# A change to a kernel

A Trainium2 kernel in raw Bass. Each change is traced through the code before it is run; then its result is given, and at the end why.

## The inputs

From the reference program:

~~~python
kernel_name = 'mk_gnn_preln_d1_gnn_r8_ab0a2d'
~~~

The reference program's inputs, by name, type and shape:

~~~text
x: float32 [6250, 256]
src: int32 [106250]
dst: int32 [106250]
edge_attr_32: float32 [106250, 32]
L0_gnn_ntm_w: float32 [128, 256]
L0_gnn_ntm_b: float32 [128]
L0_gnn_rtm_w: float32 [128, 32]
L0_gnn_rtm_b: float32 [128]
L0_gnn_norm_g: float32 [128]
L0_gnn_norm_b: float32 [128]
L0_gnn_l1_w: float32 [128, 384]
L0_gnn_l1_b: float32 [128]
L0_gnn_ln_g: float32 [128]
L0_gnn_ln_b: float32 [128]
L0_gnn_l2_w: float32 [128, 128]
L0_gnn_l2_b: float32 [128]
L0_gnn_mtn_w: float32 [256, 128]
~~~

## The kernel

This version passes the check below. Parts that the changes do not touch are left out, as marked.

~~~python
from contextlib import ExitStack
import concourse.bass as bass
from concourse import mybir
ALU = mybir.AluOpType
ACT = mybir.ActivationFunctionType
F32 = mybir.dt.float32
BF16 = mybir.dt.bfloat16
I32 = mybir.dt.int32
U32 = mybir.dt.uint32
P = 128
EPS = 1e-5
NODES, HID, FEAT, RBF = 6250, 256, 128, 32
EDGES = 106250
CT = 4
# ... lines 15 to 20 left out
X_RING = 4
LAG_STATS, LAG_RELU, LAG_TRANSPOSE, LAG_Y, LAG_PQ, LAG_SCALE = range(6)
STEPS = CHUNKS + LAG_SCALE
GT = 8
HALF = GT // 2
GROUP = GT * P
PAIRS = -(-EDGES // (2 * GROUP))
GROUPS = 2 * PAIRS
EDGE_TILES = GROUPS * GT
PAD_EDGES = EDGE_TILES * P
REAL_TILES = -(-EDGES // P)
assert EDGE_TILES - HALF < REAL_TILES
HEAD_PAIRS, TAIL_PAIRS = 2, 2
assert PAIRS % 2 == 0 and (PAIRS - HEAD_PAIRS - TAIL_PAIRS) % 2 == 0
WIN = 80
RBF_ROW = 96
TABLE_ROWS = 6400
WINDOWS = -(-NODES // WIN)
# ... lines 39 to 45 stand in the diff
PLACES = {(6 * k + p, place): (work, 4 * k + i) for k in range(len(VIRTUAL)) for work, i, p, place in PART_PLACES}
RELU_PAIRS = {6 * k + p: 4 * k + i for k in range(len(VIRTUAL)) for i, p in enumerate((0, 1, 2, 4))}
assert NODES + WIN <= TABLE_ROWS and WINDOWS * WIN <= TABLE_ROWS
RSQRT_MAGIC = 0x5F3759DF
NT_STEPS = 12
# ... lines 51 to 56 left out
def bass_gnn_layer(nc, x, src, dst, rbf_t, ntm_w, ntm_b, rtm_w, rtm_b, norm_g, norm_b,
                   l1_w, l1_b, ln_g, ln_b, l2_w, l2_b, mtn_w, out):
    with ExitStack() as ctx:
# ... lines 60 to 63 left out
        def sem(name):
            return ctx.enter_context(nc.semaphore(name))
# ... lines 66 to 83 left out
        mtn_t, l2_t = ml_t[:, 0:HID], ml_t[:, HID:HID + FEAT]
# ... lines 85 to 108 left out
        acc = sb("acc", [P, TABLE_ROWS])
        win_sum = sb("win_sum", [P, 2, WIN])
        gath = sb("gath", [P, 2, 2, GT, FEAT])
        onehot = sb("onehot", [P, 4, GT, WIN])
# ... lines 113 to 115 left out
        ssum = sb("ssum", [P, 2, 3 * GT])
        nt = sb("nt", [P, 3, 3 * GT])
        gel = sb("gel", [P, 2, GT, FEAT])
        acc_u = sb("acc_u", [P, 2, UNIT])
        x_u = sb("x_u", [UNIT, 4, HID])
        out_u = sb("out_u", [UNIT, 4, HID])
# ... lines 122 to 132 left out
        ysq_s = gath[:, 1, 1, :, :].rearrange("p t f -> p (t f)").rearrange("p (s n) -> p s n", s=2)
        pre_ps = psum("pre_ps", [P, 2, GROUP])
        oht_ps = psum("oht_ps", [P, GROUP])
# ... lines 136 to 142 stand in the diff
        ss_ps = agg_ps[:, 1, :]
        win_ps = agg_ps[:, 0, 0:4 * WIN].rearrange("p (s n) -> p s n", s=2)
        iota, lng_ps, lnb_ps = agg_ps[:, 1, 0:WIN], agg_ps[:, 1, P:2 * P], agg_ps[:, 1, 2 * P:3 * P]
        ntm_ps, ntm_b_ps = agg_ps[:, 1, 0:HID], agg_ps[:, 0, 0:1]
# ... lines 147 to 190 left out
        gathered = [[[sem(f"gathered{s}{h}{a}") for a in range(2)] for h in range(2)] for s in range(2)]
        gather_turn = sem("gather_turn")
        sum_ready = sem("sum_ready")
        ssum_ready = sem("ssum_ready")
        nt_step = sem("nt_step")
        norm_step = sem("norm_step")
        z_ready = sem("z_ready")
        gelu_ready = sem("gelu_ready")
        agg_ready = sem("agg_ready")
        sums_copied = sem("sums_copied")
        msg_ready = sem("msg_ready")
        agg_added = sem("agg_added")
        diag_ready = sem("diag_ready")
# ... lines 204 to 208 left out
        x_v_in = [sem(f"x_v_in{k}") for k in range(len(VIRTUAL))]
# ... lines 210 to 214 left out
        v_ht = sem("v_ht")
        v_y = sem("v_y")
        v_yc = sem("v_yc")
        v_p = sem("v_p")
        v_copied = sem("v_copied")
# ... lines 220 to 222 left out
        win_step = sem("win_step")
        clear_turn = sem("clear_turn")
        pass_begun = sem("pass_begun")
# ... lines 226 to 232 stand in the diff
        o_out = [[sem(f"o_out{s}{again}") for s in range(4)] for again in range(2)]
        def slot_loaded(n, slot):
            return 16 * ((n - slot) // 2 + 1) if isinstance(n, int) else 8 * (n - slot) + 16
        def rows_of(u):
            return min(UNIT, NODES - UNIT * u) if isinstance(u, int) else UNIT
        def later(n, least):
            return not isinstance(n, int) or n >= least
        def own_slot(u):
            return u % 2 if u < UNITS - 2 else 2 + u % 2
        def slot_turn(u, slot):
            return slot_loaded(u, slot) if slot < 2 else 16
        def load_x_unit(sp, u, slot, again):
            if slot < 2 and later(u, 2):
                sp.wait_ge(fin_ready[again], u - 1)
            n = rows_of(u)
            sp.dma_start(x_u[0:n, slot, :], x[bass.ds(u * UNIT, n), :]).then_inc(x_u_in[again][slot], 16)
        def store_unit(sp, u, slot, again):
# ... lines 250 to 277 stand in the diff
                unit(u, u)
            with eng.Fori(0, UNITS // 2 - 2) as i:
                for j in range(2):
                    unit(2 * i + (2 + j), j)
            for u in range(UNITS - 2, UNITS):
                unit(u, u % 2)
        def gathered_by(g, results):
# ... lines 285 to 305 stand in the diff
        def pass_sync(sp, results=False):
            def loads(g, h, warm):
                start = sp.value_load(base[0:1, bass.ds(g, 1)], min_val=0, max_val=NODES)
                if warm:
                    sp.wait_ge(pre_ready, g - 1)
                sp.dma_start(edge_t[RBF_ROW:P, h, :], rbf_t[:, bass.ds(g * GROUP, GROUP)])\
# ... lines 312 to 318 stand in the diff
                    if not first:
                        for h in range(2):
                            for a in range(2):
                                sp.wait_ge(gathered[1 - par][h][a], HALF * slot_loaded(p - 1, 1 - par))
                    sources(sp, p + 1, 1 - par)
                if results and later(p, UNIT_LAG):
                    load_x_unit(sp, p - UNIT_LAG, 1 - par, 0)
                if results and later(p, UNIT_LAG + 2):
# ... lines 327 to 333 stand in the diff
                load_x_unit(sp, UNITS - UNIT_LAG, own_slot(UNITS - UNIT_LAG), 0)
# ... lines 335 to 341 stand in the diff
                    g = 2 * p + h
                    if results and g in VIRTUAL:
                        continue
                    if warm:
# ... lines 346 to 360 stand in the diff
            def one_hot(g, slot, reused):
                if reused:
                    dve.wait_ge(agg_ready, g - 3)
# ... lines 364 to 368 left out
            def window_start(g):
                return dve.value_load(base[0:1, bass.ds(g, 1)], min_val=0, max_val=NODES)
            def add_messages(g, h, start):
                dve.wait_ge(msg_ready, g + 2 - h)
                if later(g, 1):
                    dve.wait_ge(agg_added, g)
                window = acc[:, bass.ds(start, WIN)]
                nc.vector.tensor_tensor(window, window, msg_ps(h), ALU.add).then_inc(agg_added, 1)
            def count_diagonal(g, h, slot):
                dve.wait_ge(oht_copied, g + 1)
                if later(g, 2):
                    dve.wait_ge(msg_ready, g - 1)
                nc.vector.tensor_scalar(diag[:, h, :], ident[0:WIN, 0:WIN], counts[:, slot:slot + 1], None, ALU.mult)\
# ... lines 382 to 388 stand in the diff
                    dve.wait_ge(gelu_ready, 2 * g - 6)
                if results and g in VIRTUAL:
                    k = VIRTUAL.index(g)
                    dve.wait_ge(v_copied, 8 * k + 8)
                    dve.wait_ge(nt_step, NT_STEPS * (12 * k + 15))
                    for t in range(GT):
                        ins = nc.vector.scalar_tensor_tensor(
                            z[:, par, h, t, :], x_v[:, k * GT + t, 0:FEAT], nt[:, 1, GT + t:GT + t + 1],
                            pre_ps[:, h, t * FEAT:(t + 1) * FEAT], ALU.mult, ALU.add)
# ... lines 398 to 440 stand in the diff
                for a in range(2):
                    for t in range(a * HALF, (a + 1) * HALF):
                        if beside_rstd:
                            rstd_step(p, par, h + 1, n)
                            n += 1
                        ins = nc.vector.scalar_tensor_tensor(
                            z[:, par, h, t, :], z[:, par, h, t, :], nt[:, 1, 2 * h * GT + t:2 * h * GT + t + 1],
                            lng_ps, ALU.mult, ALU.mult)
                    ins.then_inc(norm_step, 1)
# ... lines 450 to 461 stand in the diff
            def stats(k, tiles):
                dve.wait_ge(x_v_in[k], 16 * GT)
                if k > 0:
# ... lines 465 to 478 left out
            def keep_root(p):
                dve.wait_ge(nt_step, NT_STEPS * (2 * p + 1))
                if p > 0:
                    dve.wait_ge(v_relu, 4 * (p // 6))
# ... lines 483 to 503 stand in the diff
                    one_hot(2 * p + 2 + h, (2 * par + h + 2) % 4, not first)
                    if not first:
                        starts.append(window_start(2 * p - 2 + h))
                for n in range(NT_STEPS):
                    rstd_step(p, par, 0, n)
                    if not first and n >= NT_STEPS - 4:
                        h, part = divmod(n - (NT_STEPS - 4), 2)
# ... lines 511 to 518 left out
                if results and later(p, UNIT_LAG):
                    add_x_unit(dve, p - UNIT_LAG, 1 - par, 0)
                if results and p % 6 >= 2 and p // 6 + 1 < len(VIRTUAL):
                    stats(p // 6 + 1, range(2 * (p % 6 - 2), 2 * (p % 6 - 1)))
            one_hot(0, 0, False)
# ... lines 524 to 535 stand in the diff
                if reused:
                    act.wait_ge(pre_ready, g - 1)
                if later(g, 4):
                    act.wait_ge(diag_ready, g - 3)
                nc.scalar.activation(edge_t[0:WIN, h, :], oht_bf[0:WIN, :], ACT.Copy,
                                     accum_out=counts[:, slot:slot + 1])\
                  .then_inc(oht_copied, 1)
            def copy_sums(g, h, reused):
                act.wait_ge(agg_ready, g + 2 - h)
                if reused:
# ... lines 546 to 569 stand in the diff
                    act.wait_ge(v_turned, i)
                for t in range(2):
                    col = i % 4 * 2 + t
# ... lines 573 to 575 left out
            def read_part(p, place):
                if (p, place) not in PLACES:
                    return
                work, i = PLACES[p, place]
                if work == "T":
                    act.wait_ge(v_turned, i + 1)
                    if i > 0:
                        act.wait_ge(v_y, i)
                    nc.scalar.activation(ht_v[:, :, :].rearrange("p k n -> p (k n)"), v_ps, ACT.Copy).then_inc(v_ht, 1)
                elif work == "Y":
                    act.wait_ge(v_y, i + 1)
                    if i > 0:
                        act.wait_ge(v_p, i)
                    nc.scalar.activation(yc_v[:, :], v_ps[:, 0:2 * P], ACT.Identity, bias=ntm_bc[:, 0:1])\
                      .then_inc(v_yc, 1)
                    nc.scalar.activation(ysq_v[:, :], v_ps[:, 0:2 * P], ACT.Square, bias=ntm_bc[:, 0:1])\
                      .then_inc(v_yc, 1)
                else:
                    act.wait_ge(v_p, i + 1)
                    nc.scalar.activation(x_v[:, 2 * i:2 * i + 2, 0:FEAT],
                                         v_ps[:, 0:2 * FEAT].rearrange("p (t f) -> p t f", t=2), ACT.Copy)\
                      .then_inc(v_copied, 1)
                    if i >= 4:
                        act.wait_ge(nt_step, NT_STEPS * 2 * (6 * (i // 4) + 1) + 1)
# ... lines 600 to 606 stand in the diff
                        for before in range(2):
# ... lines 608 to 636 stand in the diff
            def transposes(g, slot):
                pe.wait_ge(s_ready, g + 1)
                if not (isinstance(g, int) and g == 0):
                    pe.wait_ge(oht_copied, g)
                for t in range(GT):
                    ins = nc.tensor.transpose(oht_bf[0:WIN, t * P:(t + 1) * P], bf16_view(slot, t), ident_bf[:, :])
                ins.then_inc(oht_ready, 1)
            def product(g, h, reused):
                pe.wait_ge(oht_copied, g + 1)
                pe.wait_ge(rbf_in[h], slot_loaded(g, h))
                pe.wait_ge(q_in[h], slot_loaded(g, h))
                if reused:
                    pe.wait_ge(sum_ready, 2 * g - 2)
                for t in range(GT):
                    ins = nc.tensor.matmul(pre_ps[:, h, t * FEAT:(t + 1) * FEAT],
# ... lines 652 to 678 stand in the diff
                        pe.wait_ge(v_copied, 2 * i)
                    for half in range(2):
                        for t in range(2):
# ... lines 682 to 684 left out
                elif work == "Y":
                    pe.wait_ge(v_ht, i + 1)
# ... lines 687 to 690 left out
                else:
                    pe.wait_ge(v_yc, 2 * i + 2)
                    for t in range(2):
                        nc.tensor.matmul(v_ps[:, t * FEAT:(t + 1) * FEAT], yc_v[:, t * P:(t + 1) * P],
                                         ab_t[:, 0:FEAT], start=True, stop=True)
                    for t in range(2):
# ... lines 697 to 748 stand in the diff
        def missed_passes(eng, edge_pass, results_again=None, begin=None):
            eng.wait_ge(idx_done, N_IDX)
            missed = eng.value_load(miss_i[0:1, 0:1], min_val=0, max_val=PAD_EDGES + GROUPS)
            with eng.If(missed > 0):
                eng.drain().then_inc(pass_end, 1)
                with eng.Fori(0, WINDOWS) as r:
                    if begin:
                        begin(eng, r)
                    eng.wait_ge(windows_set, r + 1)
                    eng.sem_inc(pass_begun, 1)
                    edge_pass(eng)
                    eng.drain().then_inc(pass_end, 1)
                if results_again:
                    eng.wait_ge(pass_end, ENGINES * (WINDOWS + 1))
                    results_again(eng)
        def missed_passes_vector(dve):
            dve.wait_ge(idx_done, N_IDX)
            missed = dve.value_load(miss_i[0:1, 0:1], min_val=0, max_val=PAD_EDGES + GROUPS)
            with dve.If(missed > 0):
# ... lines 768 to 771 left out
                nc.vector.memset(base[:, :], -WIN).then_inc(win_step, 1)
                dve.wait_ge(win_step, 2)
                nc.vector.tensor_tensor(rel[:, :], dst_f[:, :], miss[:, :], ALU.add).then_inc(win_step, 1)
# ... lines 775 to 798 left out
                    chunk(2 * i + (2 + j), j, CT, P)
            chunk(FULL_CHUNKS, FULL_CHUNKS % 2, 1, LAST_ROWS)
# ... lines 801 to 807 stand in the diff
            for slot in range(2):
                sp.wait_ge(o_out[0][slot], 16 * (UNITS // 2 - 1))
                sp.wait_ge(o_out[0][2 + slot], 16)
        def results_again_sync(sp):
# ... lines 812 to 818 left out
            for slot in range(2):
                sp.wait_ge(o_out[1][slot], 16 * (UNITS // 2))
# ... lines 821 to 893 left out
        def nodes_scalar(act):
            def relu(k, slot, part):
                if chunk_of(k, LAG_RELU):
# ... lines 897 to 900 left out
                    for t in part:
                        if t < tiles:
                            xt = x_s[0:rows, c % X_RING * CT + t, :]
                            ins = nc.scalar.activation(h_s[0:rows, 1 - slot, t, :], xt, ACT.Relu,
                                                       bias=rs[0:rows, 1 - slot, 5, t:t + 1],
                                                       scale=rs[0:rows, 1 - slot, 4, t:t + 1])
                            if t == tiles - 1:
                                ins.then_inc(h_ready, 1)
            def step(k, slot):
                if chunk_of(k, LAG_SCALE):
# ... lines 911 to 913 left out
                    act.wait_ge(p_out[1 - slot], slot_loaded(c, 1 - slot))
                    for t in range(tiles):
                        ins = nc.scalar.activation(pq_s[0:rows, 1 - slot, t, 0:FEAT],
                                                   pq_ps[0:rows, 1 - slot, 0, t, :], ACT.Copy,
                                                   scale=rs[0:rows, 1 - slot, 4, CT + t:CT + t + 1])
# ... lines 919 to 931 left out
                if chunk_of(k, LAG_TRANSPOSE):
# ... lines 933 to 937 left out
                    nc.scalar.activation(ht_s[:, slot, 1, 0:n], ht_ps[:, 1, 0:n], ACT.Copy).then_inc(ht_copied[1], 1)
# ... lines 939 to 1252 left out
~~~

## The check

Each version is built for the chip and then run in the instruction-level simulator with its race detector on. The run must end, and the outputs must be finite and agree with the reference within bounds. A version can fail by a data race, a semaphore race, a deadlock, NaN or inf, wrong values, a read of memory that it has not written, or a refusal by the build. The simulator fills memory that was never written with NaN and refuses most reads of bytes that still belong to an earlier tile.

## Change 1, to the kernel above

~~~diff
--- before.py
+++ after.py
@@ -39,7 +39,7 @@
 UNIT, UNIT_LAG = 121, 3
 UNITS = -(-NODES // UNIT)
 assert UNITS == PAIRS
-VIRTUAL = [12 * k + 16 for k in range(8)]
+VIRTUAL = [12 * k + 19 for k in range(8)]
 PARTS = 4 * len(VIRTUAL)
 PART_PLACES = [("T", 0, 0, 1), ("Y", 0, 1, 0), ("P", 0, 1, 1), ("T", 1, 2, 0), ("Y", 1, 2, 1), ("P", 1, 3, 0),
                ("T", 2, 3, 1), ("Y", 2, 4, 0), ("P", 2, 4, 1), ("T", 3, 5, 0), ("Y", 3, 5, 1), ("P", 3, 6, 0)]
@@ -136,7 +136,7 @@
         agg_ps = psum("agg_ps", [P, 2, 512])
         pq_ps = pre_ps[:, :, :].rearrange("p s (k t f) -> p s k t f", k=2, t=CT)
         oht_bf = oht_ps[:, 0:512].bitcast(BF16)
-        res_ps = oht_ps[:, 512:512 + HID]
+        res_ps = agg_ps[:, :, 384:384 + HID // 2]
         v_ps = oht_ps[:, 512:1024]
         ht_ps = oht_ps[:, :].rearrange("p (k n) -> p k n", k=2)
         y_ps = agg_ps[:, 0, :]
@@ -226,7 +226,7 @@
         reset_asked = sem("reset_asked")
         reset_begun = sem("reset_begun")
         gathers_reset = sem("gathers_reset")
-        acc_copied = [sem("acc_copied"), sem("acc_copied_again")]
+        acc_copied = sem("acc_copied")
         res_ready = [sem("res_ready"), sem("res_ready_again")]
         fin_ready = [sem("fin_ready"), sem("fin_ready_again")]
         x_u_in = [[sem(f"x_u_in{s}{again}") for s in range(4)] for again in range(2)]
@@ -250,28 +250,37 @@
             sp.wait_ge(fin_ready[again], u + 1)
             n = rows_of(u)
             sp.dma_start(out[bass.ds(u * UNIT, n), :], out_u[0:n, slot, :]).then_inc(o_out[again][slot], 16)
-        def copy_acc_unit(act, u, slot, again):
-            if not again:
-                act.wait_ge(agg_added, 2 * (min(u + 2, PAIRS) if isinstance(u, int) else u + 2))
+        def copy_acc_unit(act, u, slot):
             if later(u, 2):
-                act.wait_ge(res_ready[again], u - 1)
+                act.wait_ge(res_ready[1], u - 1)
             n = rows_of(u)
-            nc.scalar.activation(acc_u[:, slot % 2, 0:n], acc[:, bass.ds(u * UNIT, n)], ACT.Copy)\
-              .then_inc(acc_copied[again], 1)
+            nc.scalar.activation(acc_u[:, slot, 0:n], acc[:, bass.ds(u * UNIT, n)], ACT.Copy).then_inc(acc_copied, 1)
+        def res_of(u, again):
+            if not again and u >= UNITS - 2:
+                return pre_ps[:, u % 2, 0:HID].rearrange("p (a f) -> p a f", a=2)
+            return res_ps
         def result_unit(pe, u, slot, again):
-            pe.wait_ge(acc_copied[again], u + 1)
-            if later(u, 1):
+            n = rows_of(u)
+            if again:
+                pe.wait_ge(acc_copied, u + 1)
+                lhs = acc_u[:, slot, 0:n]
+            else:
+                pe.wait_ge(agg_added, 2 * min(u + 2, PAIRS))
+                lhs = acc[:, u * UNIT:u * UNIT + n]
+            if later(u, 1) and (again or u < UNITS - 2):
                 pe.wait_ge(fin_ready[again], u)
-            n = rows_of(u)
-            nc.tensor.matmul(res_ps[0:n, :], acc_u[:, slot % 2, 0:n], mtn_t, start=True, stop=True)\
-              .then_inc(res_ready[again], 1)
+            for a in range(2):
+                ins = nc.tensor.matmul(res_of(u, again)[0:n, a, :], lhs, mtn_t[:, a * P:(a + 1) * P],
+                                       start=True, stop=True)
+            ins.then_inc(res_ready[again], 1)
         def add_x_unit(dve, u, slot, again):
             dve.wait_ge(res_ready[again], u + 1)
             dve.wait_ge(x_u_in[again][slot], slot_turn(u, slot))
             if slot < 2 and later(u, 2):
                 dve.wait_ge(o_out[again][slot], slot_loaded(u, slot) - 16)
             n = rows_of(u)
-            nc.vector.tensor_tensor(out_u[0:n, slot, :], res_ps[0:n, :], x_u[0:n, slot, :], ALU.add)\
+            nc.vector.tensor_tensor(out_u[0:n, slot, :].rearrange("p (a f) -> p a f", a=2), res_of(u, again)[0:n, :, :],
+                                    x_u[0:n, slot, :].rearrange("p (a f) -> p a f", a=2), ALU.add)\
               .then_inc(fin_ready[again], 1)
         def over_units(eng, unit):
             for u in range(2):
@@ -285,21 +294,19 @@
             if not results:
                 return HALF * slot_loaded(g // 2, g // 2 % 2)
             return 16 * HALF * sum(n not in VIRTUAL for n in range(g % 4, g + 1, 4))
-        def parts_done(p, place):
-            done = [w for (q, at), (w, i) in PLACES.items() if (q, at) < (p, place)]
-            return [done.count(w) for w in "TYP"]
-        def over_pairs(eng, pair, unrolled):
+        def over_pairs(eng, pair, last_pair, unrolled):
             if unrolled:
-                for p in range(PAIRS):
-                    pair(p, p % 2, p == 0, p >= 2, p == PAIRS - 1)
-                return
-            for p in range(HEAD_PAIRS):
-                pair(p, p % 2, p == 0, p >= 2, False)
-            with eng.Fori(0, (PAIRS - HEAD_PAIRS - TAIL_PAIRS) // 2) as i:
-                for j in range(2):
-                    pair(2 * i + (HEAD_PAIRS + j), j, False, True, False)
-            for p in range(PAIRS - TAIL_PAIRS, PAIRS):
-                pair(p, p % 2, False, True, p == PAIRS - 1)
+                for p in range(PAIRS - 1):
+                    pair(p, p % 2, p == 0, p >= 2)
+            else:
+                for p in range(HEAD_PAIRS):
+                    pair(p, p % 2, p == 0, p >= 2)
+                with eng.Fori(0, (PAIRS - HEAD_PAIRS - TAIL_PAIRS) // 2) as i:
+                    for j in range(2):
+                        pair(2 * i + (HEAD_PAIRS + j), j, False, True)
+                for p in range(PAIRS - TAIL_PAIRS, PAIRS - 1):
+                    pair(p, p % 2, False, True)
+            last_pair()
         def sources(sp, p, par):
             sp.dma_start(src_s[:, par, :], src[bass.ds(p, 1), :, :].rearrange("a p t -> (a p) t"))\
               .then_inc(src_in[par], 16)
@@ -312,7 +319,7 @@
                   .then_inc(rbf_in[h], 16)
                 sp.dma_start(win_q[0:WIN, h, :], q_table[bass.ds(start, WIN), :])\
                   .then_inc(q_in[h], 16)
-            def pair(p, par, first, warm, last):
+            def pair(p, par, first, warm, last=False):
                 for h in range(2):
                     loads(2 * p + h, h, not first)
                 if not results and not last:
@@ -327,7 +334,7 @@
                     store_unit(sp, p - UNIT_LAG - 2, 1 - par, 0)
             if not results:
                 sources(sp, 0, 0)
-            over_pairs(sp, pair, results)
+            over_pairs(sp, pair, lambda: pair(PAIRS - 1, 1, False, True, True), results)
             if results:
                 for u in range(UNITS - 2, UNITS):
                     load_x_unit(sp, u, own_slot(u), 0)
@@ -335,7 +342,7 @@
                 for u in range(UNITS - UNIT_LAG - 2, UNITS):
                     store_unit(sp, u, own_slot(u), 0)
         def pass_gpsimd(pool, results=False):
-            def pair(p, par, first, warm, last):
+            def pair(p, par, first, warm):
                 if not results:
                     pool.wait_ge(src_in[par], slot_loaded(p, par))
                 for h in range(2):
@@ -346,15 +353,13 @@
                         pool.wait_ge(sum_ready, 2 * g - 6)
                     pool.sem_inc(gather_turn, 1)
                     for t in range(GT):
-                        if last and g * GT + t >= REAL_TILES:
-                            continue
                         pool.indirect_dma_start(
                             out=gath[:, par, h, t, :], out_offset=None, in_=p_table,
                             in_offset=bass.IndirectOffsetOnAxis(
                                 ap=(src_all[:, g * GT + t:g * GT + t + 1] if results else
                                     src_s[:, par, h * GT + t:h * GT + t + 1]).bitcast(U32), axis=0),
                         ).then_inc(gathered[par][h][t // (GT // 2)], 16)
-            over_pairs(pool, pair, results)
+            over_pairs(pool, pair, lambda: pair(PAIRS - 1, 1, False, True), results)
         def msg_ps(h):
             return win_ps[:, h, WIN:2 * WIN]
         def pass_vector(dve, results=False):
@@ -382,7 +387,7 @@
                   .then_inc(diag_ready, 1)
             def add_sums(g, h):
                 add_messages(g, h, window_start(g))
-            def add_gathered(p, par, h, warm):
+            def add_gathered(p, par, h, warm, halves=(0, 1)):
                 g = 2 * p + h
                 dve.wait_ge(pre_ready, g + 1)
                 if warm:
@@ -398,43 +403,54 @@
                         if t % HALF == HALF - 1:
                             ins.then_inc(sum_ready, 1)
                     return
-                for a in range(2):
+                for a in halves:
                     t = slice(a * HALF, (a + 1) * HALF)
-                    unread = EDGE_TILES - REAL_TILES if isinstance(p, int) and (p, h, a) == (PAIRS - 1, 1, 1) else 0
-                    dve.wait_ge(gathered[par][h][a],
-                                (gathered_by(g, True) if results else HALF * slot_loaded(p, par)) - 16 * unread)
+                    dve.wait_ge(gathered[par][h][a], gathered_by(g, True) if results else HALF * slot_loaded(p, par))
                     nc.vector.tensor_tensor(
                         z[:, par, h, t, :],
                         pre_ps[:, h, :].rearrange("p (t f) -> p t f", t=GT)[:, t, :],
                         gath[:, par, h, t, :], ALU.add).then_inc(sum_ready, 1)
+            def root_step(done, n, first, count, out_of):
+                var, y, t = (nt[:, k, first:first + count] for k in range(3))
+                if n > 0:
+                    dve.wait_ge(nt_step, done + n)
+                if n == 0:
+                    ins = nc.vector.tensor_scalar(var, out_of, 1.0 / FEAT, EPS, ALU.mult, ALU.add)
+                elif n == 1:
+                    ins = nc.vector.tensor_scalar(t.bitcast(I32), var.bitcast(I32), 1, None, ALU.logical_shift_right)
+                elif n == 2:
+                    ins = nc.vector.tensor_scalar(y.bitcast(I32), t.bitcast(I32), -1.0, float(RSQRT_MAGIC),
+                                                  ALU.mult, ALU.add)
+                elif n % 3 == 0:
+                    ins = nc.vector.tensor_tensor(t, y, y, ALU.mult)
+                elif n % 3 == 1:
+                    ins = nc.vector.scalar_tensor_tensor(t, t, -0.5, var, ALU.mult, ALU.mult)
+                else:
+                    ins = nc.vector.scalar_tensor_tensor(y, t, 1.5, y, ALU.add, ALU.mult)
+                ins.then_inc(nt_step, 1)
             def rstd_step(p, par, h, n):
-                done = NT_STEPS * (2 * p + h) + n
-                tiles = slice(2 * h * GT, (2 * h + 1) * GT)
+                first, count = 2 * h * GT, GT
                 if results and h == 0 and p % 6 < 2 and p // 6 < len(VIRTUAL) + p % 6 and p != 1:
-                    tiles = slice(0, 2 * GT)
-                var, y, t = nt[:, 0, tiles], nt[:, 1, tiles], nt[:, 2, tiles]
+                    count = 2 * GT
                 if n == 0:
                     dve.wait_ge(ssum_ready, 2 * p + h + 1)
-                    if tiles.stop == 2 * GT and p % 6 == 0:
+                    if count == 2 * GT and p % 6 == 0:
                         dve.wait_ge(v_var, p // 6 + 1)
-                    elif tiles.stop == 2 * GT:
+                    elif count == 2 * GT:
                         dve.wait_ge(v_copied, 8 * (p // 6))
-                    ins = nc.vector.tensor_scalar(var, ssum[:, par, tiles], 1.0 / FEAT, EPS, ALU.mult, ALU.add)
-                else:
-                    dve.wait_ge(nt_step, done)
-                    if n == 1:
-                        ins = nc.vector.tensor_scalar(t.bitcast(I32), var.bitcast(I32), 1, None,
-                                                      ALU.logical_shift_right)
-                    elif n == 2:
-                        ins = nc.vector.tensor_scalar(y.bitcast(I32), t.bitcast(I32), -1.0,
-                                                      float(RSQRT_MAGIC), ALU.mult, ALU.add)
-                    elif n % 3 == 0:
-                        ins = nc.vector.tensor_tensor(t, y, y, ALU.mult)
-                    elif n % 3 == 1:
-                        ins = nc.vector.scalar_tensor_tensor(t, t, -0.5, var, ALU.mult, ALU.mult)
-                    else:
-                        ins = nc.vector.scalar_tensor_tensor(y, t, 1.5, y, ALU.add, ALU.mult)
-                ins.then_inc(nt_step, 1)
+                root_step(NT_STEPS * (2 * p + h), n, first, count, ssum[:, par, first:first + count])
+            def scale(par, h, a):
+                for t in range(a * HALF, (a + 1) * HALF):
+                    ins = nc.vector.scalar_tensor_tensor(
+                        z[:, par, h, t, :], z[:, par, h, t, :], nt[:, 1, 2 * h * GT + t:2 * h * GT + t + 1],
+                        lng_ps, ALU.mult, ALU.mult)
+                ins.then_inc(norm_step, 1)
+            def shift(par, h, a, steps):
+                dve.wait_ge(norm_step, steps)
+                t = slice(a * HALF, (a + 1) * HALF)
+                nc.vector.tensor_tensor(
+                    z[:, par, h, t, :], z[:, par, h, t, :],
+                    lnb_ps.unsqueeze(1).to_broadcast([P, HALF, FEAT]), ALU.add).then_inc(z_ready, 1)
             def normalise(p, par, h, beside_rstd):
                 n = 0
                 dve.wait_ge(nt_step, NT_STEPS * (2 * p + h + 1))
@@ -450,12 +466,7 @@
                     if beside_rstd:
                         rstd_step(p, par, h + 1, n)
                         n += 1
-                    dve.wait_ge(norm_step, 4 * p + (2 * h + a + 1))
-                    t = slice(a * HALF, (a + 1) * HALF)
-                    nc.vector.tensor_tensor(
-                        z[:, par, h, t, :], z[:, par, h, t, :],
-                        lnb_ps.unsqueeze(1).to_broadcast([P, HALF, FEAT]),
-                        ALU.add).then_inc(z_ready, 1)
+                    shift(par, h, a, 4 * p + (2 * h + a + 1))
                 if beside_rstd:
                     for n in range(n, NT_STEPS):
                         rstd_step(p, par, h + 1, n)
@@ -483,21 +494,47 @@
                 nc.vector.tensor_copy(rm_v[:, 0, :], nt[:, 1, GT:2 * GT]).then_inc(v_norm, 1)
                 nc.vector.scalar_tensor_tensor(rm_v[:, 1, :], mv_v[:, :, 0], -1.0, nt[:, 1, GT:2 * GT],
                                                ALU.mult, ALU.mult).then_inc(v_norm, 1)
-            def pair(p, par, first, warm, last):
-                if last:
-                    for h in range(2):
-                        add_gathered(p, par, h, warm)
-                        if h == 1:
-                            for before in range(2):
-                                add_sums(2 * p - 2 + before, before)
-                            for now in range(2):
-                                count_diagonal(2 * p + now, now, 2 * par + now)
-                        for n in range(NT_STEPS):
-                            rstd_step(p, par, h, n)
-                        normalise(p, par, h, False)
-                    if results:
-                        add_x_unit(dve, p - UNIT_LAG, 1 - par, 0)
-                    return
+            def last_pair():
+                p, par = PAIRS - 1, 1
+                done = NT_STEPS * 2 * p
+                add_gathered(p, par, 1, True)
+                for h in range(2):
+                    add_sums(2 * p - 2 + h, h)
+                for h in range(2):
+                    count_diagonal(2 * p + h, h, 2 * par + h)
+                dve.wait_ge(ssum_ready, 2 * p + 1)
+                for n in range(NT_STEPS):
+                    root_step(done, n, 2 * GT, GT, ssum[:, par, 2 * GT:3 * GT])
+                dve.wait_ge(nt_step, done + NT_STEPS)
+                for a in range(2):
+                    scale(par, 1, a)
+                    shift(par, 1, a, 4 * p + a + 1)
+                if results:
+                    add_x_unit(dve, UNITS - 4, own_slot(UNITS - 4), 0)
+                for a in range(2):
+                    add_gathered(p, par, 0, True, [a])
+                    if a == 0:
+                        if results:
+                            add_x_unit(dve, UNITS - 3, own_slot(UNITS - 3), 0)
+                        add_last_messages(2 * p, 1)
+                    done += NT_STEPS
+                    dve.wait_ge(ssum_ready, 2 * p + 2 + a)
+                    for n in range(NT_STEPS):
+                        root_step(done, n, a * HALF, HALF, ssum[:, par, a * HALF:(a + 1) * HALF])
+                    dve.wait_ge(nt_step, done + NT_STEPS)
+                    scale(par, 0, a)
+                    shift(par, 0, a, 4 * p + a + 3)
+                add_last_messages(2 * p + 1, 0)
+                if results:
+                    for u in range(UNITS - 2, UNITS):
+                        add_x_unit(dve, u, own_slot(u), 0)
+            def add_last_messages(turn, h):
+                start = window_start(GROUPS - 2 + h)
+                dve.wait_ge(msg_ready, turn + 1)
+                dve.wait_ge(agg_added, turn)
+                window = acc[:, bass.ds(start, WIN)]
+                nc.vector.tensor_tensor(window, window, msg_ps(h), ALU.add).then_inc(agg_added, 1)
+            def pair(p, par, first, warm):
                 starts = []
                 for h in range(2):
                     add_gathered(p, par, h, warm)
@@ -524,12 +561,7 @@
             one_hot(1, 1, False)
             if results:
                 stats(0, range(GT))
-            over_pairs(dve, pair, results)
-            for h in range(2):
-                add_sums(GROUPS - 2 + h, h)
-            if results:
-                for u in range(UNITS - UNIT_LAG, UNITS):
-                    add_x_unit(dve, u, own_slot(u), 0)
+            over_pairs(dve, pair, last_pair, results)
         def pass_scalar(act, results=False):
             def copy_one_hot(g, h, slot, reused):
                 act.wait_ge(oht_ready, g + 1)
@@ -546,24 +578,28 @@
                     act.wait_ge(msg_ready, g - 1)
                 nc.scalar.activation(win_sum[:, h, :], win_ps[:, h, 0:WIN], ACT.Copy)\
                   .then_inc(sums_copied, 1)
+            def square(par, h, tiles):
+                for t in tiles:
+                    ins = nc.scalar.activation(gel[:, h, t, :], z[:, par, h, t, :], ACT.Square,
+                                               accum_out=ssum[:, par, 2 * h * GT + t:2 * h * GT + t + 1])
+                return ins
             def squares(p, par, h, first):
                 g = 2 * p + h
                 if not first:
                     act.wait_ge(agg_ready, g - 1)
-                for t in range(GT):
-                    if t % HALF == 0:
-                        act.wait_ge(sum_ready, 2 * g + 1 + t // HALF)
-                    ins = nc.scalar.activation(gel[:, h, t, :], z[:, par, h, t, :], ACT.Square,
-                                               accum_out=ssum[:, par, 2 * h * GT + t:2 * h * GT + t + 1])
+                for a in range(2):
+                    act.wait_ge(sum_ready, 2 * g + 1 + a)
+                    ins = square(par, h, range(a * HALF, (a + 1) * HALF))
                 ins.then_inc(ssum_ready, 1)
+            def gelu_half(par, h, a):
+                t = slice(a * HALF, (a + 1) * HALF)
+                nc.scalar.activation(gel[:, h, t, :], z[:, par, h, t, :], ACT.Gelu).then_inc(gelu_ready, 1)
             def gelu(p, par, h):
                 g = 2 * p + h
                 act.wait_ge(ssum_ready, g + 1)
                 for a in range(2):
                     act.wait_ge(z_ready, 2 * g + 1 + a)
-                    t = slice(a * HALF, (a + 1) * HALF)
-                    nc.scalar.activation(gel[:, h, t, :], z[:, par, h, t, :], ACT.Gelu)\
-                      .then_inc(gelu_ready, 1)
+                    gelu_half(par, h, a)
             def relu(i):
                 act.wait_ge(v_norm, 2 * (i // 4) + 2)
                 if i > 0:
@@ -600,7 +636,7 @@
                     col = GT + i % 4 * 2
                     nc.scalar.activation(ssum[:, 1, col:col + 2], v_ps[:, 2 * FEAT:2 * FEAT + 2], ACT.Copy)\
                       .then_inc(v_copied, 1)
-            def pair(p, par, first, warm, last):
+            def pair(p, par, first, warm):
                 for h in range(2):
                     squares(p, par, h, first)
                     if h == 0 and not first:
@@ -608,29 +644,40 @@
                             copy_sums(2 * p - 2 + before, before, warm)
                     if results and h == 1:
                         read_part(p, 0)
-                    if not last:
-                        copy_one_hot(2 * p + 2 + h, h, (2 * par + h + 2) % 4, True)
-                    if last:
-                        gelu(p, par, h)
-                    if last and results and h == 0:
-                        copy_acc_unit(act, p - UNIT_LAG, 1 - par, 0)
-                if results and not last and later(p, UNIT_LAG):
-                    copy_acc_unit(act, p - UNIT_LAG, 1 - par, 0)
+                    copy_one_hot(2 * p + 2 + h, h, (2 * par + h + 2) % 4, True)
                 if results and p in RELU_PAIRS:
                     relu(RELU_PAIRS[p])
-                if not last:
-                    for h in range(2):
-                        gelu(p, par, h)
+                for h in range(2):
+                    gelu(p, par, h)
                 if results:
                     read_part(p, 1)
+            def last_sums(turn, h):
+                act.wait_ge(agg_ready, turn + 1)
+                act.wait_ge(msg_ready, 2 * PAIRS - 2)
+                nc.scalar.activation(win_sum[:, h, :], win_ps[:, h, 0:WIN], ACT.Copy).then_inc(sums_copied, 1)
+            def last_pair():
+                p, par = PAIRS - 1, 1
+                act.wait_ge(agg_ready, 2 * p)
+                act.wait_ge(sum_ready, 4 * p + 2)
+                square(par, 1, range(GT)).then_inc(ssum_ready, 1)
+                for h in range(2):
+                    copy_sums(2 * p - 2 + h, h, True)
+                act.wait_ge(ssum_ready, 2 * p + 1)
+                for a in range(2):
+                    act.wait_ge(z_ready, 4 * p + a + 1)
+                    gelu_half(par, 1, a)
+                for a in range(2):
+                    act.wait_ge(sum_ready, 4 * p + 3 + a)
+                    square(par, 0, range(a * HALF, (a + 1) * HALF)).then_inc(ssum_ready, 1)
+                    if a == 0:
+                        last_sums(2 * p, 1)
+                    act.wait_ge(ssum_ready, 2 * p + 2 + a)
+                    act.wait_ge(z_ready, 4 * p + 3 + a)
+                    gelu_half(par, 0, a)
+                last_sums(2 * p + 1, 0)
             copy_one_hot(0, 0, 0, False)
             copy_one_hot(1, 1, 1, False)
-            over_pairs(act, pair, results)
-            for h in range(2):
-                copy_sums(GROUPS - 2 + h, h, True)
-            if results:
-                for u in range(UNITS - UNIT_LAG, UNITS):
-                    copy_acc_unit(act, u, own_slot(u), 0)
+            over_pairs(act, pair, last_pair, results)
         def bf16_view(slot, t):
             return onehot[:, slot, t, :].bitcast(BF16)[:, 1::2]
         def pass_tensor(pe, results=False):
@@ -652,27 +699,29 @@
                                            edge_t[:, h, t * P:(t + 1) * P], win_q[:, h, :],
                                            start=True, stop=True)
                 ins.then_inc(pre_ready, 1)
+            def sum_tile(h, slot, t, start):
+                return nc.tensor.matmul(win_ps[:, h, 0:WIN], gel[:, h, t, :], onehot[:, slot, t, :],
+                                        start=start, stop=(t == GT - 1), skip_group_check=True)
             def sums(g, h, slot, reused):
                 if reused:
                     pe.wait_ge(agg_added, g - h)
                 for t in range(GT):
                     if t % HALF == 0:
                         pe.wait_ge(gelu_ready, 2 * g + 1 + t // HALF)
-                    ins = nc.tensor.matmul(win_ps[:, h, 0:WIN], gel[:, h, t, :], onehot[:, slot, t, :],
-                                           start=(t == 0 and h == 0), stop=(t == GT - 1), skip_group_check=True)
+                    ins = sum_tile(h, slot, t, t == 0 and h == 0)
                 ins.then_inc(agg_ready, 1)
             def messages(g, h):
                 pe.wait_ge(sums_copied, g + 2 - h)
                 pe.wait_ge(diag_ready, g + 1)
-                nc.tensor.matmul(msg_ps(h), l2_t, win_sum[:, h, :], start=(h == 0), stop=False, skip_group_check=True)
+                message(h, h == 0)
+            def message(h, start):
+                nc.tensor.matmul(msg_ps(h), l2_t, win_sum[:, h, :], start=start, stop=False, skip_group_check=True)
                 nc.tensor.matmul(msg_ps(h), l2b_b[:, :], diag[:, h, :], start=False, stop=True, skip_group_check=True)\
                   .then_inc(msg_ready, 1)
             def part(p, place):
                 if (p, place) not in PLACES:
                     return
                 work, i = PLACES[p, place]
-                if p >= UNIT_LAG:
-                    pe.wait_ge(fin_ready[0], p - UNIT_LAG + place)
                 if work == "T":
                     pe.wait_ge(v_relu, i + 1)
                     if i > 0:
@@ -697,52 +746,54 @@
                         ins = nc.tensor.matmul(v_ps[:, 2 * FEAT + t:2 * FEAT + t + 1], ysq_v[:, t * P:(t + 1) * P],
                                                ones[:, 0:1], start=True, stop=True)
                     ins.then_inc(v_p, 1)
-            def parts_read(p):
-                turned, y, done = parts_done(p, 1)
-                if turned:
-                    pe.wait_ge(v_ht, turned)
-                if y:
-                    pe.wait_ge(v_yc, 2 * y)
-                if done:
-                    pe.wait_ge(v_copied, 2 * done)
-            def pair(p, par, first, warm, last):
+            def pair(p, par, first, warm):
                 for h in range(2):
-                    if not last:
-                        transposes(2 * p + 2 + h, (2 * par + h + 2) % 4)
+                    transposes(2 * p + 2 + h, (2 * par + h + 2) % 4)
                     if h == 0 and not first:
                         for before in range(2):
                             messages(2 * p - 2 + before, before)
                     if h == 0 and results:
                         part(p, 0)
-                if not last:
-                    for h in range(2):
-                        product(2 * p + 2 + h, h, True)
-                if results and not last and later(p, UNIT_LAG):
-                    parts_read(p)
+                for h in range(2):
+                    product(2 * p + 2 + h, h, True)
+                if results and later(p, UNIT_LAG):
                     result_unit(pe, p - UNIT_LAG, 1 - par, 0)
                 for h in range(2):
                     sums(2 * p + h, h, 2 * par + h, not first)
                     if results and h == 0:
                         part(p, 1)
-                    if results and last and h == 0:
-                        result_unit(pe, p - UNIT_LAG, 1 - par, 0)
+            def last_pair():
+                p, par = PAIRS - 1, 1
+                for h in range(2):
+                    messages(2 * p - 2 + h, h)
+                if results:
+                    result_unit(pe, UNITS - 4, own_slot(UNITS - 4), 0)
+                for turn, h in enumerate((1, 0)):
+                    pe.wait_ge(agg_added, 2 * p + turn)
+                    for t in range(GT):
+                        if t % HALF == 0:
+                            pe.wait_ge(gelu_ready, 4 * p + 2 * turn + 1 + t // HALF)
+                        ins = sum_tile(h, 2 * par + h, t, t == 0)
+                    ins.then_inc(agg_ready, 1)
+                    if results and turn == 0:
+                        result_unit(pe, UNITS - 3, own_slot(UNITS - 3), 0)
+                    pe.wait_ge(sums_copied, 2 * p + turn + 1)
+                    pe.wait_ge(diag_ready, 2 * p + 2)
+                    message(h, True)
+                if results:
+                    for u in range(UNITS - 2, UNITS):
+                        result_unit(pe, u, own_slot(u), 0)
             for h in range(2):
                 transposes(h, h)
                 product(h, h, False)
-            over_pairs(pe, pair, results)
-            for h in range(2):
-                messages(GROUPS - 2 + h, h)
-            if results:
-                for u in range(UNITS - UNIT_LAG, UNITS):
-                    result_unit(pe, u, own_slot(u), 0)
+            over_pairs(pe, pair, last_pair, results)
         def reset_gathers(pool, r):
             pool.wait_ge(reset_asked, r + 1)
             pool.sem_inc(reset_begun, 1)
             for par in range(2):
                 for h in range(2):
                     for a in range(2):
-                        unread = EDGE_TILES - REAL_TILES if par == h == a == 1 else 0
-                        pool.wait_ge(gathered[par][h][a], gathered_by(GROUPS - 4 + 2 * par + h, True) - 16 * unread)
+                        pool.wait_ge(gathered[par][h][a], gathered_by(GROUPS - 4 + 2 * par + h, True))
                         pool.dma_reset(range(gathered[par][h][a].num, gathered[par][h][a].num + 1))
                         pool.sem_clear(gathered[par][h][a])
             pool.sem_inc(gathers_reset, 1)
@@ -801,7 +852,7 @@
         def results_again_tensor(pe):
             over_units(pe, lambda u, slot: result_unit(pe, u, slot, 1))
         def results_again_scalar(act):
-            over_units(act, lambda u, slot: copy_acc_unit(act, u, slot, 1))
+            over_units(act, lambda u, slot: copy_acc_unit(act, u, slot))
         def results_again_vector(dve):
             over_units(dve, lambda u, slot: add_x_unit(dve, u, slot, 1))
         def results_stored(sp):
~~~

### Trace

1. Hunks in the diff's order.
- `VIRTUAL` becomes 19, 31, ..., 103.
- `res_ps` moves from `oht_ps[:, 512:768]` to `agg_ps[:, :, 384:512]`, both banks of `agg_ps`.
- `acc_copied` becomes one semaphore. `result_unit` reads `acc` directly in the first pass, issues two matmuls, and uses `pre_ps` for the last two units.
- `parts_done` goes; `over_pairs` takes a `last_pair`.
- Sync and gpsimd: the skip of unread tiles goes, and the `16 * unread` terms with it.
- Vector: `halves`, `root_step`, `scale`, `shift`, `last_pair`, `add_last_messages`.
- Scalar: `square`, `gelu_half`, `last_sums`, `last_pair`; the first-pass `copy_acc_unit` goes.
- Tensor: `sum_tile`, `message`, `last_pair`; the `fin_ready` wait in `part` and `parts_read` go.
- `reset_gathers` loses `unread`; the repeat path takes the new signatures.

2. Constants. `PAIRS` = ceil(106250/2048) = 52, `GROUPS` = 104, `EDGE_TILES` = 832, `REAL_TILES` = 831, `UNITS` = 52. Every virtual group now has g % 4 = 3, so par 1, h 1. Group 12k+19 is in pair 6k+9. Its root is made at pair 6k+7, and the wait `NT_STEPS * (12 * k + 15)` matches that. Columns `GT:2*GT` of `nt` are next rewritten at pair 6k+12 at the earliest, later on the same engine. For k = 7 the root comes at p = 49 (8 < 8 + 1), and group 103 is used at p = 51. This closes.

3. Gather counts. Does anything still expect the missing tile? In the results pass group 103 is skipped whole; `gathered_by(103, True)` gives 64 * 18 = 1152, and 18 groups are issued. In a missed pass all eight tiles are issued against `HALF * slot_loaded(51, 1)` = 1664. `src` is viewed by pair as full `P` by 2*`GT` blocks, so tile 831 has indices; the values are in lines left out. The counts agree.

4. Does `last_pair` deadlock? With p = 51, Vector adds h=1 (`sum_ready` 206). Scalar waits for 206, raises `ssum_ready` to 103, and copies sums 100 and 101. PE messages reach 102; `add_sums` brings `agg_added` to 102; `z_ready` goes to 206 and `gelu_ready` follows. PE sums h=1, giving `agg_ready` 103. Vector's h=0 first half gives 207. Scalar squares (`ssum_ready` 104), and `last_sums(102, 1)` gives `sums_copied` 103. Message h=1 gives `msg_ready` 103, then `agg_added` is 103. PE begins h=0, the second half gives 208 and `ssum_ready` 105, and the final message takes `agg_added` to 104. Units 50 and 51 wait for 104. No cycle appears.

5. Units in the last pair. Unit 48 needs `fin_ready` 48 and `agg_added` 100, and unit 49 needs 49 and 102; both are met. Unit 49's x load waits for `fin_ready` 48, already raised by unit 47. Units 50 and 51 use slots 2 and 3, and separate `pre_ps` regions that Vector finished reading before `agg_added` reached 104. These close.

6. Does reading `acc` directly race with later window adds? PE waits for `agg_added` at 2*(u+2), the same threshold that `copy_acc_unit` used. Any later window must start beyond column 121*(u+1). Pairs advance about 120.5 nodes, so pair u+2 starts near 120.5*(u+2), which is beyond it. The threshold is not weakened.

7. Accumulation bits. `res_ps` half a=0 is in the bank that holds `win_ps` (columns 0 to 319), half a=1 in the bank of `lng_ps` and `lnb_ps`. The Trainium skill's PSUM page says `first_mm` clears bits over the whole bank on the quadrants written, not data. In an ordinary pair `result_unit` follows both finished messages and precedes `sums` h=0, which itself starts. Between `sums` h=0 and h=1 only `part` runs, in another bank. In the last pair every sum and message starts its own group. The sums stay right, and `lng_ps` keeps its data.

8. Do engines now meet in one bank? The PSUM page says TensorE writing and VectorE or ScalarE reading the same bank and quadrant at once is a collision even at disjoint columns. Take p = 10, u = 7. PE issues `product(22)` and `product(23)`, the latter after `sum_ready` 44, so Vector has finished both `add_gathered` calls. Then come `agg_added` 18 and `fin_ready` 7, both met in pair 9, and the matmuls into both banks. Vector goes on to `rstd_step` and `normalise`, reading `lng_ps` and `lnb_ps` in bank 1. It waits for `res_ready` only in `add_x_unit`, at the pair's end. PE waits for nothing raised after `normalise`. No line orders PE's bank 1 write against Vector's bank 1 reads.

9. A second meeting. After `res_ready` 8, PE proceeds to `sums(20)` and `sums(21)`, writing `win_ps` in bank 0, gated by `gelu_ready` and `agg_added`. Vector raises the last `z_ready` of pair 10 and then runs `add_x_unit(7)`, reading `res_ps` in bank 0 and bank 1. `sums` never waits for `fin_ready` 8; the next such wait is in pair 11's `result_unit`. So the residual read can coincide with the sums' writes, and that overlap is the natural schedule.

10. A third. In `last_pair` PE issues `result_unit(49)` right after raising `agg_ready` to 103. Scalar's `last_sums(102, 1)` reads `win_ps[:, 1, 0:WIN]` in bank 0 on that same signal. Unit 49's waits, 102 and 49, are unrelated to that copy.

11. Is bank ordering something the unchanged lines keep? `messages` h=0 waits for `sums_copied` g+2, so for the h=1 copy whose columns it does not write. `add_messages` h=0 waits for both messages, and `copy_sums` h=0 for both sums. Byte overlap needs none of these; they help keep the bank that holds `win_ps` to one engine at a time. The moved `res_ps` breaks that scheme. At byte granularity alone, PE's reuse of `res_ps` is closed by `pe.wait_ge(fin_ready[again], u)` and the reads are closed by `res_ready`.

12. Removed waits. `parts_read` and the `fin_ready` wait in `part` guarded `res_ps` against `v_ps` in one bank of `oht_ps`. With `res_ps` gone from there, v parts are chained by `v_ht`, `v_yc`, `v_p` and `v_copied`. These removals are sound.

13. Repeat path. `results_again_tensor` waits for `acc_copied` u+1; `res_of` returns `res_ps` for a loop index because `not again` is false first. No reader of `lng_ps` runs beside it. It closes.

14. Ranking. Counts, order and values hold. The fault met first is the shared PSUM bank: PE writing both `agg_ps` banks while Vector reads `lng_ps`, or reads `res_ps` beside `sums`, with no semaphore between. It arises from pair 3 on. The forecast is a data race reported as a bank conflict. The remaining doubt is whether the detector compares banks or bytes; by bytes the version would pass.

Verdict before the run: it fails with a data race (chance of passing: 33 in 100).

### Result

The version failed with a data race.

~~~text
PsumBankConflict: PSUM bank conflict (core 0): PE WRITE(agg_ps) and the earlier DVE READ(agg_ps) both use PSUM bank 6, partitions 0-31, and nothing orders them: the earlier instruction is DVE instruction #498 and engine PE is only synchronized with DVE instructions through #484.
Prior Instruction I-15581 : DVE TensorTensor out=[dt.float32@acc_set:R[DVE_tmp_15584][[6400, 128], [1, 80]]] in=[dt.float32@acc_set:R[DVE_tmp_15584][[6400, 128], [1, 80]], dt.float32@agg_ps_set+240:[[1024, 128], [1, 80]]] op=AluOpType.add  update:S[agg_added]++1
Current Instruction I-6277 :  PE Matmult wait:S[agg_added]>=4 out=[dt.float32@agg_ps_set+384:[[1024, 121], [1, 128]]] in=[dt.float32@ml_t_set:[[384, 128], [1, 128]], dt.float32@acc_set:[[6400, 128], [1, 121]]] start_tensor_calc=True stop_tensor_calc=True tile_size=(128, 128) tile_position=(0, 0) 
~~~

## Trying a fix

PE's `result_unit` for unit 0, in pair 3, writes `agg_ps` from column 384, in bank 6. Its wait, `agg_added` >= 4, covers the adds of groups 0 to 3. DVE instruction #498 reads `agg_ps` from column 240, which is `msg_ps(1)`: group 5's `add_messages`, raising `agg_added` to 6. PE knows DVE only through #484. Step 11 names the broken scheme; steps 8 and 9 name other meetings from the same line, `res_ps = agg_ps[...]`. An `agg_added` wait would leave those, since DVE reads `lng_ps` throughout `normalise`. One repair is a bank whose other readers PE can await. `oht_ps` from column 512 is shared only with `v_ps` in this pass. The moved line is undone, and both guards between `res_ps` and `v_ps` return.

~~~diff
--- before.py
+++ after.py
@@ -137,5 +137,5 @@
         pq_ps = pre_ps[:, :, :].rearrange("p s (k t f) -> p s k t f", k=2, t=CT)
         oht_bf = oht_ps[:, 0:512].bitcast(BF16)
-        res_ps = agg_ps[:, :, 384:384 + HID // 2]
+        res_ps = oht_ps[:, 512:512 + HID].rearrange("p (a f) -> p a f", a=2)
         v_ps = oht_ps[:, 512:1024]
         ht_ps = oht_ps[:, :].rearrange("p (k n) -> p k n", k=2)
@@ -295,4 +295,7 @@
                 return HALF * slot_loaded(g // 2, g // 2 % 2)
             return 16 * HALF * sum(n not in VIRTUAL for n in range(g % 4, g + 1, 4))
+        def parts_done(p, place):
+            done = [w for (q, at), (w, i) in PLACES.items() if (q, at) < (p, place)]
+            return [done.count(w) for w in "TYP"]
         def over_pairs(eng, pair, last_pair, unrolled):
             if unrolled:
@@ -723,4 +726,6 @@
                     return
                 work, i = PLACES[p, place]
+                if p >= UNIT_LAG:
+                    pe.wait_ge(fin_ready[0], p - UNIT_LAG + place)
                 if work == "T":
                     pe.wait_ge(v_relu, i + 1)
@@ -758,4 +763,8 @@
                     product(2 * p + 2 + h, h, True)
                 if results and later(p, UNIT_LAG):
+                    turned, y, done = parts_done(p, 1)
+                    pe.wait_ge(v_ht, turned)
+                    pe.wait_ge(v_yc, 2 * y)
+                    pe.wait_ge(v_copied, 2 * done)
                     result_unit(pe, p - UNIT_LAG, 1 - par, 0)
                 for h in range(2):
~~~

`agg_ps` returns to sums, messages and constants, so the meetings of steps 8 to 10 go too. In the second `oht_ps` bank, `fin_ready` holds each part until DVE has read the residual, and the `v_*` waits hold each residual until ACT has read the parts. The last part is in pair 48, so `last_pair` needs no such wait. No wait cycle appears in the recount. The risk is a second fault in the new last pair or the shifted `VIRTUAL`, which rests partly on left-out lines. Chance of passing: 80 in 100.

The patched version passed the check.

The run confirms that moving `res_ps` back, with its guards, removes the conflict; the patched version was not run on a chip. The patch cures the fault and gives up that move and the removal of the guards; neither guard was tested alone. "Group 5's `add_messages`" is an inference: the pair's call stands in left-out lines. `part(p, 1)` still stands before `sums` h=1, which therefore queues behind its `fin_ready` wait.

## Why change 1 failed

The rule that decides is the PSUM page's: a TensorE write and a VectorE read must be ordered by bank and quadrant, even when their columns differ. Before the change, `res_ps` lay in `oht_ps`, where `parts_read` and the `fin_ready` wait in `part` ordered it against `v_ps`. A chip would be harmed if the two overlapped: the page measures `PSUM_COLLISION` and wrong reads for such a pair. That overlap is not run.

The trace in hindsight. Steps 8 and 11 decided it: `res_ps` in `agg_ps` has no bank ordering. The exact pair was missed. Step 7 counts the "finished messages" but not the adds that read them, and step 8 passes from `add_gathered` to "`rstd_step` and `normalise`, reading `lng_ps`" without those adds.

Step 14 is false in "The fault met first is ... while Vector reads `lng_ps`, or reads `res_ps`": the reported read is of `msg_ps(1)`. Step 7 is false in "In the last pair every sum and message starts its own group": `messages` passes `h == 0` as the start flag, so group 101's message starts none and relies on the bits that group 100's message cleared. That error did not cause the failure.

The patched version puts both guards back because `res_ps` and `v_ps` again share columns as well as a bank; no run with `res_ps` in `oht_ps` left either out.

Step 6 rests on a guess about evenly spread destinations, and step 9's order after the last `z_ready` rests partly on left-out lines. The result settles step 14's doubt: the detector compares banks. The collisions of steps 8, 9 and 10 are not shown by the failing run; the patched version has none of them, since its `res_ps` is outside `agg_ps`.

To carry over. When a PSUM output moves into free columns of a bank already in use, list every read or write of that bank in the same quadrants, including reads nested in other steps, and check that each one by another engine is ordered against the output's new writes and against its new reads, even at disjoint columns.
